# A change to a kernel

A Trainium2 kernel in raw Bass. Each change is traced through the code before it is run; then its result is given, and at the end why.

## The inputs

From the reference program:

~~~python
kernel_name = 'mk_audio_tower_d1_tok_audfeat512_r4_019199'
~~~

The reference program's inputs, by name, type and shape:

~~~text
x: float32 [128, 125, 128]
L0_tok_Wf: float32 [128, 128]
L0_tok_bf: float32 [128]
L0_tok_Wi: float32 [128, 128]
L0_tok_bi: float32 [128]
L0_tok_Wh: float32 [128, 128]
L0_tok_bh: float32 [128]
L0_attn_mask: bool [512, 512]
L0_attn_padding_mask: bool [4, 512]
L0_attn_wq: float32 [128, 128]
L0_attn_bq: float32 [128]
L0_attn_wk: float32 [128, 128]
L0_attn_bk: float32 [128]
L0_attn_wv: float32 [128, 128]
L0_attn_bv: float32 [128]
L0_attn_wg: float32 [128, 128]
L0_attn_bg: float32 [128]
L0_attn_wo: float32 [128, 128]
L0_attn_bo: float32 [128]
L0_attn_fc1_w: float32 [512, 128]
L0_attn_fc1_b: float32 [512]
L0_attn_fc2_w: float32 [128, 512]
L0_attn_fc2_b: float32 [128]
L0_attn_ln_ffn_g: float32 [512]
L0_attn_ln_ffn_b: float32 [512]
L0_attn_n0_g: float32 [128]
L0_attn_n0_b: float32 [128]
L0_attn_n1_g: float32 [128]
L0_attn_n1_b: float32 [128]
L0_ffn_router_w: float32 [64, 128]
L0_ffn_bias: float32 [64]
L0_ffn_shared_w_gate: float32 [2, 64, 128]
L0_ffn_shared_w_up: float32 [2, 64, 128]
L0_ffn_shared_w_down: float32 [2, 128, 64]
L0_ffn_w_gate: float32 [64, 64, 128]
L0_ffn_w_up: float32 [64, 64, 128]
L0_ffn_w_down: float32 [64, 128, 64]
~~~

## The kernel

This version passes the check below. Parts that the changes do not touch are left out, as marked.

~~~python
import concourse.bass as bass
from concourse import mybir
from contextlib import ExitStack
SEQS, T_IN, D = 128, 125, 128
T = T_IN + 1
GS = 4
GROUPS = SEQS // GS
N = GS * T
HEADS, KD = 8, 16
FC = 4
E, F = 64, 64
PAIRS = E // 2 + 1
# ... lines 13 to 36 stand in the diff
    fp32, f32r = mybir.dt.float32, mybir.dt.float32r
    bf16, fp16 = mybir.dt.bfloat16, mybir.dt.float16
# ... lines 39 to 41 left out
    with ctx:
# ... lines 43 to 46 left out
        def sem(name):
            return ctx.enter_context(nc.semaphore(name))
        whi = sb("whi", [128, 3, PAIRS * 128], f32r)
        wlo = sb("wlo", [128, 3, PAIRS * 128], f32r)
# ... lines 51 to 61 left out
        dmt = sb("dmt", [T, HEADS, T])
        dsum = sb("dsum", [T, HEADS])
        bdm = sb("bdm", [D, D])
        hm = sb("hm", [D, HEADS])
        keepm = sb("keepm", [D, N])
        before = sb("before", [T, T], bf16)
        all1 = sb("all1", [T, T], bf16)
        ones = sb("ones", [T, 1])
        mhalf = sb("mhalf", [T, GS * HEADS])
# ... lines 71 to 77 left out
        col = {n: cols[:, i:i + 1] for i, n in enumerate(
            ["bf", "bi", "bh", "bq", "bg", "bo", "n0_g", "n0_b", "n1_g", "n1_b", "fc2_b"])}
# ... lines 80 to 84 left out
        h0 = sb("h0", [D, N])
        bds = sb("bds", [D, GS * HEADS])
        a_small = sb("a_small", [T, 6, GS * HEADS])
# ... lines 88 to 90 left out
        b_sq = sb("b_sq", [D, 2, N])
        b_x1 = sb("b_x1", [D, N])
        b_mix = sb("b_mix", [D, N])
        hb = sb("hb", [D, N])
# ... lines 95 to 100 left out
        xh = sb("xh", [D, 2, N], f32r)
        xl = sb("xl", [D, 2, N], f32r)
        h1 = sb("h1", [D, 2, N])
# ... lines 104 to 111 left out
        FA = [bank("FA0"), bank("FA1")]
        FB = bank("FB")
        consts_in = sem("consts_in")
        stage_in = [sem(f"stage_in{i}") for i in range(FC)]
        setup_act, setup_dve, setup_pool, setup_pe = sem("setup_act"), sem("setup_dve"), sem("setup_pool"), sem("setup_pe")
# ... lines 117 to 122 stand in the diff
        block = ctx.enter_context(nc.Block())
        def seqs(t, lo=0):
            return t.rearrange("p (s t) -> p s t", t=T)[:, :, lo:T]
        tile = [ar[:, i, 0:N] for i in range(8)]
        zv = [FA[0][:, 0:GS * T_IN], FA[1][:, 0:GS * T_IN]]
        zs = [v.rearrange("p (s t) -> p s t", t=T_IN) for v in zv]
        body = lambda t: seqs(t, 1)
# ... lines 130 to 132 left out
        osq = ar[0:T, 1, :]
        heads = lambda t: t.rearrange("p (g k) -> p g k", k=KD)
        over_heads = lambda t: t.unsqueeze(2).to_broadcast([T, GS * HEADS, KD])
# ... lines 136 to 141 left out
        router_out = FB[0:T, 0:GS * E].rearrange("p (s e) -> p s e", e=E)
        chunks = [(k, c, min(512, PAIRS * 128 - c)) for k in range(3) for c in range(0, PAIRS * 128, 512)]
        const_loads = [
# ... lines 145 to 152 left out
            (cols[:, 6:7], w["n0_g"]), (cols[:, 7:8], w["n0_b"]), (cols[:, 8:9], w["n1_g"]), (cols[:, 9:10], w["n1_b"]),
            (cols[:, 10:11], w["fc2_b"]), (wfc1[:, :], w["fc1"]), (wfc2[:, :, :], w["fc2"]), (bfc1[:, :], w["fc1_b"]),
            (lng[:, :], w["lng"]), (lnb[:, :], w["lnb"]), (jmat[:, :], w["jmat"]), (wrt[:, :], w["router"]),
            (brt[:, :], w["rbias"].to_broadcast([T, E])), (before[:, :], w["before"]), (all1[:, :], w["all1"]),
            (pick[:, :], w["pick"]),
# ... lines 158 to 173 stand in the diff
            return g * SHARED
        @block.sync
        def _(sp):
# ... lines 177 to 179 left out
            for n, (k, c, width) in enumerate(chunks):
                if n >= FC:
                    sp.wait_ge(setup_act, n - FC + 1)
                    sp.wait_ge(setup_pool, n - FC + 1)
                sp.dma_start(ff[:, n % FC, 0:width], w["experts"][:, k, c:c + width]).then_inc(stage_in[n % FC], 16)
# ... lines 185 to 204 stand in the diff
            mm = nc.tensor.matmul
            def one_pass(outp, lhs, rhs, start=True, stop=True):
# ... lines 207 to 209 left out
            def variance(dst, sq, n, start=True, stop=True):
                for s in range(GS):
                    last = mm(dst[0:T, s:s + 1], sq[:, s * T:(s + 1) * T], nth[:, n:n + 1], start=start and s == 0,
                              stop=stop and s == GS - 1, skip_group_check=True)
                return last
            def spread(dst, rs):
                for s in range(GS):
                    last = mm(dst[:, s * T:(s + 1) * T], rs[:, s:s + 1].to_broadcast([T, 128]), ident[:, :],
                              start=True, stop=True, is_transpose=True)
                return last
            def stage_a(p, a):
                if p == 0:
                    pe.wait_ge(x_in, 16 * (a + 1))
                    if from_group(a, 1):
# ... lines 224 to 260 stand in the diff
                           start=s == 0, stop=False, skip_group_check=True)
                    for h in range(HEADS):
                        mm(FA[0][0:T, :].rearrange("p (s c) -> p s c", c=D)[:, :, h * KD:(h + 1) * KD], dmt[:, h, :],
                           kv[:, :, D + h * KD:D + (h + 1) * KD], start=False, stop=h == HEADS - 1, skip_group_check=True)
                    for s in range(GS):
# ... lines 266 to 277 stand in the diff
                if p == 0:
                    pe.wait_ge(a_dve, did(A_DVE, "r", b))
                    if from_group(b, 1):
# ... lines 281 to 293 stand in the diff
                        mm(FB[:, 0:N], wfc1[:, j * D:(j + 1) * D], b_x1[:, :], start=True, stop=True).then_inc(b_pe, 1)
                if p == 11:
                    pe.wait_ge(b_dve, did(B_DVE, "hs2", b))
                    mm(FB[:, 0:N], jmat[:, :], b_mix[:, :], start=True, stop=True).then_inc(b_pe, 1)
                if p == 13:
                    pe.wait_ge(b_act, did(B_ACT, "fsq1", b))
                    pe.wait_ge(b_dve, did(B_DVE, "c_3", b))
                    variance(FB, b_sq[:, 0, :], 1, start=True, stop=False)
                    variance(FB, b_sq[:, 1, :], 1, start=False, stop=False).then_inc(b_pe, 1)
                if p == 14:
# ... lines 304 to 341 stand in the diff
                        for earlier in range(s):
                            last = mm(FB[0:T, s * E:(s + 1) * E], all1[:, :], mask[:, earlier, :], start=first, stop=False,
                                      skip_group_check=True)
                            first = False
                        if s < GS:
                            last = mm(FB[0:T, s * E:(s + 1) * E], before[:, :], mask[:, s, :], start=first, stop=False,
# ... lines 348 to 354 stand in the diff
                    last.then_inc(b_pe, 1)
            def product(dst, kind, p, hi, lo, start, stop):
                cs = slice(p * 128, (p + 1) * 128)
# ... lines 358 to 360 left out
            def down(p, g, n, buf):
                pe.wait_ge(hl_done, n + 1)
# ... lines 363 to 373 stand in the diff
                            pe.wait_ge(b_pool, did(B_POOL, "xl", g))
                        if from_group(g, 1) or p >= 2:
                            pe.wait_ge(silu_done, n - 1)
                        product(PG[b2], 0, p, xh[:, par, :], xl[:, par, :], True, True).then_inc(gate_done, 1)
                        if p >= 1:
                            pe.wait_ge(prod_done, routed_before(g) + p)
                        elif from_group(g, 1):
                            pe.wait_ge(h_done, n)
                        product(PU, 1, p, xh[:, par, :], xl[:, par, :], True, True).then_inc(up_done, 1)
                        if p != SHARED:
                            if p == 0:
                                pe.wait_ge(b_dve, did(B_DVE, "gt_lo", g))
                            if from_group(g, 1) or p >= 1:
                                pe.wait_ge(h_done, n)
                            mm(PB[:, 0:N], pick[:, p * 128:(p + 1) * 128], gt[:, :], start=True, stop=True)\
                                .then_inc(spread_done, 1)
                        if p >= LAG:
# ... lines 391 to 400 stand in the diff
                last = mm(FB[:, 0:1], wfc2[:, j, :], lnb[:, j:j + 1], start=j == 0, stop=j == FC - 1)
# ... lines 402 to 405 left out
            pipeline(pe, one)
            for p in range(PAIRS - LAG, PAIRS):
                n = (GROUPS - 1) * PAIRS + p
                down(p, GROUPS - 1, n, n % 2)
# ... lines 410 to 497 stand in the diff
                        if p == 1 and from_group(g, 1):
                            act.wait_ge(h_done, n - 1)
# ... lines 500 to 511 stand in the diff
            act.wait_ge(consts_in, CONSTS)
            act.wait_ge(setup_dve, 7)
            pipeline(act, one)
            n = GROUPS * PAIRS - 1
            split_h(n, n % 2, True)
        @block.gpsimd
        def _(pool):
# ... lines 519 to 544 stand in the diff
                        if from_group(g, 1) or p >= 2:
# ... lines 546 to 555 stand in the diff
                                   whi[:, k, c:c + width].bitcast(fp32), ALU.subtract).then_inc(setup_pool, 1)
            pool.wait_ge(setup_dve, 7)
            pipeline(pool, one)
        @block.vector
        def _(dve):
            tt, ts, stt = dve.tensor_tensor, dve.tensor_scalar, dve.scalar_tensor_tensor
            add, sub, mul = ALU.add, ALU.subtract, ALU.mult
            def stage_a(p, a):
# ... lines 564 to 662 stand in the diff
                    after("den1")
                    stt(a_small[:, 3, :], a_small[:, 3, :], -1.0, a_small[:, 3, :], mul, ALU.max).then_inc(a_dve, 1)
                    after("den2")
# ... lines 666 to 682 stand in the diff
                    stt(r_t[:, :], FA[1][:, 0:N], col["bo"], tile[2], add, add).then_inc(a_dve, 1)
            def stage_b(p, b, par):
                def after(step):
                    dve.wait_ge(b_dve, did(B_DVE, step, b))
                def var_eps(i, pe_step, eps):
                    dve.wait_ge(b_pe, did(B_PE, pe_step, b))
# ... lines 689 to 700 stand in the diff
                    tt(b_mix[:, :], b_mix[:, :], ff_tile[2], add).then_inc(b_dve, 1)
                    after("hs1")
                    tt(b_mix[:, :], b_mix[:, :], ff_tile[3], add).then_inc(b_dve, 1)
                if p in (11, 12):
                    dve.wait_ge(b_pe, did(B_PE, "mean", b))
                    for j in (2 * (p - 11), 2 * (p - 11) + 1):
# ... lines 707 to 732 stand in the diff
                    dve.memset(carrier[:, 0:1], 0.0)
                    for s in range(GS):
                        last = dve.max(top[:, s, :], lg[:, s, 0:E])
# ... lines 736 to 742 stand in the diff
                        last = dve.match_replace(matched[:, s, :], top[:, s, :], lg[:, s, :], -BIG)
                    last.then_inc(b_dve, 1)
# ... lines 745 to 757 stand in the diff
                    after("keep")
                    tt(nrun[:, :], nrun[:, :], FB[0:T, GS * E:(GS + 1) * E], sub).then_inc(b_dve, 1)
# ... lines 760 to 764 left out
                    after("gk")
# ... lines 766 to 772 stand in the diff
                    dve.tensor_copy(gt[:, :], FB[:, 0:N]).then_inc(b_dve, 1)
                    after("gt_hi")
                    tt(gt[E:2 * E, :], FB[E:2 * E, 0:N], gt[E:2 * E, :], sub).then_inc(b_dve, 1)
# ... lines 776 to 786 stand in the diff
                        dve.wait_ge(up_done, n + 1)
                        if p != SHARED:
                            if from_group(g, 1) or p >= 1:
                                dve.wait_ge(h_done, n)
                            tt(t_t[:, :], s_t[:, b2, :], PU[:, 0:N], mul).then_inc(prod_done, 1)
                            dve.wait_ge(prod_done, routed_before(g) + p + 1)
                            dve.wait_ge(spread_done, routed_before(g) + p + 1)
                            if from_group(g, 1) or p >= 2:
                                dve.wait_ge(hl_done, n - 1)
                            tt(h_t[:, b2, :], t_t[:, :], PB[:, 0:N], mul).then_inc(h_done, 1)
                        else:
                            dve.wait_ge(hl_done, n - 1)
# ... lines 799 to 808 stand in the diff
            dve.memset(h0[:, :], 0.5).then_inc(setup_dve, 4)
# ... lines 810 to 819 left out
            tt(cb[:, :], FB[:, 0:1], col["fc2_b"], add).then_inc(setup_dve, 1)
            dve.wait_ge(setup_dve, SETUP_DVE + 1)
            pipeline(dve, one)
            finish(GROUPS - 1, (GROUPS - 1) % 2)
def kernel(**inputs):
# ... lines 825 to 833 left out
    experts = np.empty((128, 3, PAIRS * 128), f32)
    for kind, (routed, shared) in enumerate((("w_gate", "shared_w_gate"), ("w_up", "shared_w_up"))):
# ... lines 836 to 842 left out
    decay = np.log(f32(1) - f32(2) ** (f32(-5) - np.arange(HEADS, dtype=f32))).astype(f32)
    dm = np.where(diff[None] >= 0, np.exp(diff[None] * decay[:, None, None]), 0).astype(f32)
# ... lines 845 to 850 left out
    arrays = {
# ... lines 852 to 860 left out
        "n1_g": column(i["L0_attn_n1_g"]), "n1_b": column(i["L0_attn_n1_b"]),
# ... lines 862 to 869 left out
        "hm": np.where(head[:, None] == np.arange(HEADS)[None, :], scale, 0).astype(f32),
# ... lines 871 to 881 left out
~~~

## The check

Each version is built for the chip and then run in the instruction-level simulator with its race detector on. The run must end, and the outputs must be finite and agree with the reference within bounds. A version can fail by a data race, a semaphore race, a deadlock, NaN or inf, wrong values, a read of memory that it has not written, or a refusal by the build. The simulator fills memory that was never written with NaN and refuses most reads of bytes that still belong to an earlier tile.

## Change 1, to the kernel above

~~~diff
--- before.py
+++ after.py
@@ -13,24 +13,28 @@
 SHARED = PAIRS - 1
 TOP_K = 6
 CAPACITY = SEQS * T * TOP_K * 2 // E
+SHIFT = 10
+HAND_OVER = 21
 LAG = 2
 BIG = 3.0e38
 A_PE = ["zf_zi", "zh", "center", "var", "spread", "kv", "qg", "outer", "mix", "turn", "wo"]
-A_ACT = ["zf", "zi", "zh", "abs", "exps", "c", "sq", "q", "g", "osq"]
+A_ACT = ["zf", "zi", "zh", "abs", "exps", "sq", "c", "q", "g", "osq"]
 A_DVE = ["mf", "mi", "mh", "n2", "d", "e", "m", "nd", "rd", "mr", "dm", "em",
          "ti", "tf", "pp", "pn", "a", "b", "den", "pd", "r1", "r2", "mv1", "mv2", "val", "s", "h1", "h2", "h3", "h",
          "ve", "src", "kv", "bd", "bds", "mu", "oc", "den1", "den2", "den3", "den4", "ovar", "ove", "on", "og", "r"]
-A_POOL = ["rs", "ors"]
+A_POOL = ["rs", "ors0", "ors1", "ors2", "ors3"]
 B_PE = ["center0", "var0", "spread0", "fc1_0", "fc1_1", "fc1_2", "fc1_3", "mean", "var1a", "var1b", "spread1", "fc2",
         "center2", "var2", "spread2", "center3", "var3", "spread3", "router", "rank", "turn"]
-B_ACT = ["c0", "sq0", "hb", "hp0", "hp1", "hp2", "hp3", "gelu", "fsq0", "fsq1", "fsq2", "fsq3", "rsb",
-         "c2", "sq2", "c3", "sq3", "xh", "exp"]
+B_ACT = ["sq0", "c0", "hp0", "hp1", "hp2", "hp3", "gelu", "fsq0", "fsq1", "fsq2", "fsq3", "rsb",
+         "sq2", "c2", "sq3", "c3", "xh", "exp"]
 B_DVE = ["ve0", "t0", "x1", "hs0", "hs1", "hs2", "c_0", "c_1", "c_2", "c_3", "ve1", "r2a", "r2",
          "ve2", "y", "h1", "ve3", "xf", "lg", "top", "big", "match", "mask", "shift",
          "z", "em", "sum", "keep", "nrun", "tot", "inv", "gk", "gate", "gt_hi", "gt_lo"]
 B_POOL = ["rs0", "rs1", "rs2", "rs3", "xl"]
 def did(steps, step, g):
     return g * len(steps) + steps.index(step) + 1
+def real(g):
+    return 0 <= g < GROUPS if isinstance(g, int) else True
 def from_group(g, n):
     return g >= n if isinstance(g, int) else True
 def audio_tower_kernel(nc, x, w, out):
@@ -117,6 +121,7 @@
         x_in, out_done = sem("x_in"), sem("out_done")
         a_pe, a_act, a_dve, a_pool = sem("a_pe"), sem("a_act"), sem("a_dve"), sem("a_pool")
         b_pe, b_act, b_dve, b_pool = sem("b_pe"), sem("b_act"), sem("b_dve"), sem("b_pool")
+        hb_done = sem("hb_done")
         gate_done, up_done, spread_done, down_done = sem("gate_done"), sem("up_done"), sem("spread_done"), sem("down_done")
         silu_done, prod_done, h_done = sem("silu_done"), sem("prod_done"), sem("h_done")
         hh_done, hl_done, out_ready = sem("hh_done"), sem("hl_done"), sem("out_ready")
@@ -158,16 +163,16 @@
         ]
         CONSTS = 16 * len(const_loads)
         SETUP_DVE = 8
-        def pipeline(eng, body):
-            body(-2, False, False, True)
-            body(-1, False, True, True)
-            body(0, True, True, True)
-            with eng.Fori(1, GROUPS - 3, 2) as g:
-                body(g, True, True, True, 1)
-                body(g + 1, True, True, True, 0)
-            body(GROUPS - 3, True, True, True)
-            body(GROUPS - 2, True, True, False)
-            body(GROUPS - 1, True, False, False)
+        def pipeline(eng, one):
+            for g in range(-3, 1):
+                one(g, g % 2)
+            with eng.Fori(0, GROUPS // 2 - 2) as pair_of_groups:
+                one(pair_of_groups * 2 + 1, 1)
+                one(pair_of_groups * 2 + 2, 0)
+            for g in range(GROUPS - 3, GROUPS):
+                one(g, g % 2)
+        def a_part(p, g):
+            return (p - SHIFT, g + 3) if p >= SHIFT else (p - SHIFT + PAIRS, g + 2)
         def pairs_before(g):
             return g * PAIRS
         def routed_before(g):
@@ -185,20 +190,16 @@
             def load_x(a):
                 sp.wait_ge(a_pe, did(A_PE, "zh", a - 1))
                 sp.dma_start(xin[:, :], x[:, bass.ds(a * GS, GS), :].rearrange("p s t -> p (s t)")).then_inc(x_in, 16)
-            def store(g):
+            def store(g, par):
                 sp.wait_ge(out_ready, g + 1)
-                par = sp_par[0]
                 sp.dma_start(out[:, bass.ds(g * N, N)], h1[:, par, :]).then_inc(out_done, 16)
-            sp_par = [0]
-            def one(g, moe, stage_b, stage_a, par=None):
-                if stage_a and from_group(g, -1):
-                    load_x(g + 2)
-                if moe and from_group(g, 1):
-                    sp_par[0] = (1 - par) if par is not None else (g - 1) % 2
-                    store(g - 1)
+            def one(g, par):
+                if real(g - 1):
+                    store(g - 1, 1 - par)
+                if real(g + 3) and from_group(g + 3, 1):
+                    load_x(g + 3)
             pipeline(sp, one)
-            sp_par[0] = (GROUPS - 1) % 2
-            store(GROUPS - 1)
+            store(GROUPS - 1, (GROUPS - 1) % 2)
             sp.wait_ge(out_done, 16 * GROUPS)
         @block.tensor
         def _(pe):
@@ -224,37 +225,38 @@
                         pe.wait_ge(a_dve, did(A_DVE, "r", a - 1))
                     mm(zv[0], wtok[:, 0, :], xin[:, :], start=True, stop=True)
                     mm(zv[1], wtok[:, 1, :], xin[:, :], start=True, stop=True).then_inc(a_pe, 1)
-                if p == 2:
+                if p == 1:
                     pe.wait_ge(a_act, did(A_ACT, "zf", a))
                     mm(zv[0], wtok[:, 2, :], xin[:, :], start=True, stop=True).then_inc(a_pe, 1)
-                if p == 17:
+                if p == 16:
                     pe.wait_ge(a_dve, did(A_DVE, "h", a))
                     pe.wait_ge(a_act, did(A_ACT, "zh", a))
                     center(FA[0], h0[:, :]).then_inc(a_pe, 1)
-                if p == 18:
+                if p == 17:
                     pe.wait_ge(a_act, did(A_ACT, "sq", a))
                     variance(FA[1], tile[1], 0).then_inc(a_pe, 1)
-                if p == 20:
+                if p == 18:
                     pe.wait_ge(a_pool, did(A_POOL, "rs", a))
+                    pe.wait_ge(a_act, did(A_ACT, "c", a))
                     spread(FA[0], a_small[:, 1, 0:GS]).then_inc(a_pe, 1)
-                if p == 21:
+                if p == 19:
                     pe.wait_ge(a_dve, did(A_DVE, "src", a))
                     for s in range(GS):
                         last = mm(FA[s // 2][0:T, (s % 2) * 2 * D:(s % 2 + 1) * 2 * D], tile[2][:, s * T:(s + 1) * T],
                                   wkv[:, :], start=True, stop=True)
                     last.then_inc(a_pe, 1)
-                if p == 22:
+                if p == 20:
                     pe.wait_ge(a_dve, did(A_DVE, "kv", a))
                     mm(FA[0][:, 0:N], wqgo[:, 0, :], tile[2], start=True, stop=True)
                     mm(FA[1][:, 0:N], wqgo[:, 1, :], tile[2], start=True, stop=True).then_inc(a_pe, 1)
-                if p == 23:
+                if p == 21:
                     pe.wait_ge(a_act, did(A_ACT, "g", a))
                     for s in range(GS):
                         mm(FA[0][:, s * D:(s + 1) * D], kv[:, s, 0:D], kv[:, s, D:2 * D], start=True, stop=True)
                     for s in range(GS):
                         last = mm(FA[1][:, s:s + 1], kv[:, s, 0:D], ones[:, :], start=True, stop=True)
                     last.then_inc(a_pe, 1)
-                if p == 24:
+                if p == 22:
                     pe.wait_ge(a_dve, did(A_DVE, "bds", a))
                     for s in range(GS):
                         mm(FA[0][0:T, s * D:(s + 1) * D], tile[6][:, s * T:(s + 1) * T], bdv[:, s, :],
@@ -266,12 +268,12 @@
                         last = mm(FA[1][0:T, s * HEADS:(s + 1) * HEADS], tile[6][:, s * T:(s + 1) * T],
                                   bds[:, s * HEADS:(s + 1) * HEADS], start=True, stop=True)
                     last.then_inc(a_pe, 1)
-                if p == 30:
+                if p == 28:
                     pe.wait_ge(a_dve, did(A_DVE, "on", a))
                     for s in range(GS):
                         last = nc.tensor.transpose(FA[0][:, s * T:(s + 1) * T], oc[:, s * D:(s + 1) * D], ident[:, :])
                     last.then_inc(a_pe, 1)
-                if p == 31:
+                if p == 29:
                     pe.wait_ge(a_dve, did(A_DVE, "og", a))
                     mm(FA[1][:, 0:N], wqgo[:, 2, :], tile[1], start=True, stop=True).then_inc(a_pe, 1)
             def stage_b(p, b, par):
@@ -281,13 +283,13 @@
                         pe.wait_ge(b_dve, did(B_DVE, "gt_lo", b - 1))
                     center(FB, r_t[:, :]).then_inc(b_pe, 1)
                 if p == 1:
-                    pe.wait_ge(b_act, did(B_ACT, "sq0", b))
+                    pe.wait_ge(b_act, did(B_ACT, "c0", b))
                     variance(FB, b_sq[:, 0, :], 0).then_inc(b_pe, 1)
-                if p == 3:
+                if p == 2:
                     pe.wait_ge(b_pool, did(B_POOL, "rs0", b))
                     spread(FB, b_small[:, 1, 0:GS]).then_inc(b_pe, 1)
                 for j in range(FC):
-                    if p == 4 + j:
+                    if p == 3 + j:
                         pe.wait_ge(b_dve, did(B_DVE, "x1", b))
                         if j:
                             pe.wait_ge(b_act, did(B_ACT, f"hp{j - 1}", b))
@@ -304,38 +306,38 @@
                     pe.wait_ge(b_act, did(B_ACT, "fsq3", b))
                     variance(FB, b_sq[:, 0, :], 1, start=False, stop=False)
                     variance(FB, b_sq[:, 1, :], 1, start=False, stop=True).then_inc(b_pe, 1)
-                if p == 16:
+                if p == 15:
                     pe.wait_ge(b_pool, did(B_POOL, "rs1", b))
                     spread(FB, b_small[:, 3, 0:GS]).then_inc(b_pe, 1)
-                if p == 17:
+                if p == 16:
                     pe.wait_ge(b_act, did(B_ACT, "rsb", b))
                     for j in range(FC):
                         last = mm(FB[:, 0:N], wfc2[:, j, :], ff_tile[j], start=j == 0, stop=j == FC - 1)
                     last.then_inc(b_pe, 1)
-                if p == 18:
+                if p == 17:
                     pe.wait_ge(b_dve, did(B_DVE, "r2", b))
                     center(FB, b_mix[:, :]).then_inc(b_pe, 1)
+                if p == 18:
+                    pe.wait_ge(b_act, did(B_ACT, "c2", b))
+                    variance(FB, b_sq[:, 0, :], 0).then_inc(b_pe, 1)
                 if p == 19:
-                    pe.wait_ge(b_act, did(B_ACT, "sq2", b))
-                    variance(FB, b_sq[:, 0, :], 0).then_inc(b_pe, 1)
-                if p == 21:
                     pe.wait_ge(b_pool, did(B_POOL, "rs2", b))
                     spread(FB, b_small[:, 5, 0:GS]).then_inc(b_pe, 1)
-                if p == 22:
+                if p == 20:
                     pe.wait_ge(b_dve, did(B_DVE, "h1", b))
                     center(FB, h1[:, par, :]).then_inc(b_pe, 1)
-                if p == 23:
-                    pe.wait_ge(b_act, did(B_ACT, "sq3", b))
+                if p == 21:
+                    pe.wait_ge(b_act, did(B_ACT, "c3", b))
                     variance(FB, b_sq[:, 0, :], 0).then_inc(b_pe, 1)
-                if p == 25:
+                if p == 22:
                     pe.wait_ge(b_pool, did(B_POOL, "rs3", b))
                     spread(FB, b_small[:, 7, 0:GS]).then_inc(b_pe, 1)
-                if p == 27:
+                if p == 23:
                     pe.wait_ge(b_dve, did(B_DVE, "xf", b))
                     for s in range(GS):
                         last = mm(FB[0:T, s * E:(s + 1) * E], b_c[:, s * T:(s + 1) * T], wrt[:, :], start=True, stop=True)
                     last.then_inc(b_pe, 1)
-                if p == 28:
+                if p == 25:
                     pe.wait_ge(b_dve, did(B_DVE, "mask", b))
                     first = True
                     for s in range(GS + 1):
@@ -348,7 +350,7 @@
                                       skip_group_check=True)
                             first = False
                     last.then_inc(b_pe, 1)
-                if p == 31:
+                if p == 29:
                     pe.wait_ge(b_dve, did(B_DVE, "gate", b))
                     for s in range(GS):
                         last = nc.tensor.transpose(FB[:, s * T:(s + 1) * T], g2[:, s, :], ident[:, :])
@@ -363,11 +365,9 @@
                 if p == 0 and from_group(g, 1):
                     pe.wait_ge(out_ready, g)
                 product(ACC, 2, p, hh[:, buf, :], hl[:, buf, :], p == 0, p == SHARED).then_inc(down_done, 1)
-            def one(g, moe, with_b, with_a, par=None):
-                if par is None:
-                    par = g % 2
+            def one(g, par):
                 for p in range(PAIRS):
-                    if moe:
+                    if real(g):
                         n = pairs_before(g) + p
                         b2 = (par + p) % 2
                         if p == 0:
@@ -391,10 +391,11 @@
                             down(p - LAG, g, n - LAG, b2)
                         elif from_group(g, 1):
                             down(PAIRS + p - LAG, g - 1, n - LAG, b2)
-                    if with_b:
+                    if real(g + 1):
                         stage_b(p, g + 1, 1 - par)
-                    if with_a:
-                        stage_a(p, g + 2)
+                    q, a = a_part(p, g)
+                    if real(a):
+                        stage_a(q, a)
             pe.wait_ge(consts_in, CONSTS)
             pe.wait_ge(setup_dve, SETUP_DVE - 1)
             for j in range(FC):
@@ -410,88 +411,89 @@
         @block.scalar
         def _(act):
             go = nc.scalar.activation
-            def stage_a(p, a):
-                if p == 1:
+            def stage_a(p, early, a):
+                if p == 1 and early:
                     act.wait_ge(a_pe, did(A_PE, "zf_zi", a))
                     go(body(tile[0]), zs[0], ACT.Identity, bias=col["bf"]).then_inc(a_act, 1)
                     go(body(tile[1]), zs[1], ACT.Identity, bias=col["bi"]).then_inc(a_act, 1)
-                if p == 3:
+                if p == 2 and not early:
                     act.wait_ge(a_pe, did(A_PE, "zh", a))
                     go(body(tile[2]), zs[0], ACT.Identity, bias=col["bh"]).then_inc(a_act, 1)
+                if p == 3 and not early:
                     act.wait_ge(a_dve, did(A_DVE, "mi", a))
                     go(body(tile[0]), body(tile[0]), ACT.Abs)
                     go(body(tile[1]), body(tile[1]), ACT.Abs).then_inc(a_act, 1)
-                if p == 7:
+                if p == 6 and not early:
                     act.wait_ge(a_act, did(A_ACT, "abs", a))
                     act.wait_ge(a_dve, did(A_DVE, "em", a))
                     for t, sign in ((tile[0], -1.0), (tile[1], -1.0), (tile[5], 1.0), (tile[4], 1.0), (step_t[:, :], 1.0),
                                     (tile[7], 1.0), (tile[3], -1.0), (tile[2], 1.0)):
                         last = go(body(t), body(t), ACT.Exp, scale=sign)
                     last.then_inc(a_act, 1)
-                if p == 18:
+                if p == 17 and early:
                     act.wait_ge(a_pe, did(A_PE, "center", a))
+                    go(tile[1], FA[0][:, 0:N], ACT.Square).then_inc(a_act, 1)
                     go(tile[0], FA[0][:, 0:N], ACT.Copy).then_inc(a_act, 1)
-                    go(tile[1], FA[0][:, 0:N], ACT.Square).then_inc(a_act, 1)
-                if p == 23:
+                if p == 21 and early:
                     act.wait_ge(a_pe, did(A_PE, "qg", a))
                     go(tile[6], FA[0][:, 0:N], ACT.Identity, bias=col["bq"]).then_inc(a_act, 1)
                     go(tile[7], FA[1][:, 0:N], ACT.Silu, bias=col["bg"]).then_inc(a_act, 1)
-                if p == 26:
+                if p == 23 and not early:
                     act.wait_ge(a_dve, did(A_DVE, "oc", a))
                     go(osq, oc, ACT.Square).then_inc(a_act, 1)
             def center_square(pe_step, b):
                 act.wait_ge(b_pe, did(B_PE, pe_step, b))
+                go(b_sq[:, 0, :], FB[:, 0:N], ACT.Square).then_inc(b_act, 1)
                 go(b_c[:, :], FB[:, 0:N], ACT.Copy).then_inc(b_act, 1)
-                go(b_sq[:, 0, :], FB[:, 0:N], ACT.Square).then_inc(b_act, 1)
-            def stage_b(p, b, par):
-                if p == 1:
+            def stage_b(p, early, b, par):
+                if p == 1 and early:
                     center_square("center0", b)
-                    if from_group(b, 1):
-                        act.wait_ge(b_dve, did(B_DVE, "h1", b - 1))
-                    go(hb[:, :], h0[:, :], ACT.Identity, bias=col["n1_b"]).then_inc(b_act, 1)
                 for j in range(FC):
-                    if p == 5 + j:
+                    if p == 4 + j and early:
                         act.wait_ge(b_pe, did(B_PE, f"fc1_{j}", b))
                         go(ff_tile[j], FB[:, 0:N], ACT.Identity, bias=bfc1[:, j:j + 1]).then_inc(b_act, 1)
-                if p == 9:
+                if p == 8 and not early:
                     act.wait_ge(b_act, did(B_ACT, "hp3", b))
                     for j in range(FC):
                         last = go(ff_tile[j], ff_tile[j], ACT.Gelu)
                     last.then_inc(b_act, 1)
-                if p == 12:
+                if p == 12 and not early:
                     for j in (0, 1):
                         act.wait_ge(b_dve, did(B_DVE, f"c_{j}", b))
                         go(b_sq[:, j, :], ff_tile[j], ACT.Square).then_inc(b_act, 1)
-                if p == 13:
+                if p == 14 and early:
                     act.wait_ge(b_pe, did(B_PE, "var1a", b))
                     for j in (2, 3):
                         act.wait_ge(b_dve, did(B_DVE, f"c_{j}", b))
                         go(b_sq[:, j - 2, :], ff_tile[j], ACT.Square).then_inc(b_act, 1)
-                if p == 17:
+                if p == 16 and early:
                     act.wait_ge(b_pe, did(B_PE, "spread1", b))
                     go(b_mix[:, :], FB[:, 0:N], ACT.Copy).then_inc(b_act, 1)
-                if p == 19:
+                if p == 18 and early:
                     center_square("center2", b)
-                if p == 23:
+                if p == 21 and early:
                     center_square("center3", b)
-                if p == 26:
+                if p == 23 and not early:
                     act.wait_ge(b_dve, did(B_DVE, "xf", b))
                     if from_group(b, 2):
                         act.wait_ge(up_done, pairs_before(b - 1))
                     go(xh[:, par, :], b_c[:, :], ACT.Copy).then_inc(b_act, 1)
-                if p == 29:
+                if p == 25 and not early:
                     act.wait_ge(b_dve, did(B_DVE, "shift", b))
                     go(ee, ee, ACT.Exp).then_inc(b_act, 1)
+            def hand_over(a):
+                act.wait_ge(a_dve, did(A_DVE, "h", a))
+                if from_group(a, 1):
+                    act.wait_ge(b_dve, did(B_DVE, "h1", a - 1))
+                go(hb[:, :], h0[:, :], ACT.Identity, bias=col["n1_b"]).then_inc(hb_done, 1)
             def split_h(n, buf, has_down):
                 act.wait_ge(h_done, n + 1)
                 if has_down:
                     act.wait_ge(down_done, n - 1)
                 go(hh[:, buf, :], h_t[:, buf, :], ACT.Copy).then_inc(hh_done, 1)
-            def one(g, moe, with_b, with_a, par=None):
-                if par is None:
-                    par = g % 2
+            def one(g, par):
                 for p in range(PAIRS):
-                    if moe:
+                    if real(g):
                         n = pairs_before(g) + p
                         b2 = (par + p) % 2
                         act.wait_ge(gate_done, n + 1)
@@ -500,12 +502,19 @@
                         elif p != 1 and (from_group(g, 1) or p >= 2):
                             act.wait_ge(prod_done, routed_before(g) + p - 1)
                         go(s_t[:, b2, :], PG[b2][:, 0:N], ACT.Silu).then_inc(silu_done, 1)
-                        if from_group(g, 1) or p >= 1:
-                            split_h(n - 1, 1 - b2, from_group(g, 1) or p >= 3)
-                    if with_b:
-                        stage_b(p, g + 1, 1 - par)
-                    if with_a:
-                        stage_a(p, g + 2)
+                    q, a = a_part(p, g)
+                    if real(g + 1):
+                        stage_b(p, True, g + 1, 1 - par)
+                    if real(a):
+                        stage_a(q, True, a)
+                    if real(g) and (from_group(g, 1) or p >= 1):
+                        split_h(n - 1, 1 - b2, from_group(g, 1) or p >= 3)
+                    if real(g + 1):
+                        stage_b(p, False, g + 1, 1 - par)
+                    if real(a):
+                        stage_a(q, False, a)
+                    if p == HAND_OVER and real(g + 2):
+                        hand_over(g + 2)
             for n, (k, c, width) in enumerate(chunks):
                 act.wait_ge(stage_in[n % FC], 16 * (n // FC + 1))
                 go(whi[:, k, c:c + width], ff[:, n % FC, 0:width], ACT.Copy).then_inc(setup_act, 1)
@@ -519,26 +528,26 @@
             def power(sem_done, dst, src, width):
                 pool.tensor_tensor(dst, src, mhalf[:, 0:width], ALU.pow).then_inc(sem_done, 1)
             def stage_a(p, a):
-                if p == 19:
+                if p == 16:
                     pool.wait_ge(a_dve, did(A_DVE, "ve", a))
                     power(a_pool, a_small[:, 1, 0:GS], a_small[:, 0, 0:GS], GS)
-                if p == 27:
-                    pool.wait_ge(a_dve, did(A_DVE, "ove", a))
-                    power(a_pool, a_small[:, 5, :], a_small[:, 4, :], GS * HEADS)
+                for i in range(GS):
+                    if p == 23 + i:
+                        pool.wait_ge(a_dve, did(A_DVE, "ove", a))
+                        hs = slice(i * HEADS, (i + 1) * HEADS)
+                        power(a_pool, a_small[:, 5, hs], a_small[:, 4, hs], HEADS)
             def stage_b(p, b, par):
-                for i, at in enumerate((2, 15, 20, 24)):
+                for i, at in enumerate((0, 13, 17, 20)):
                     if p == at:
                         pool.wait_ge(b_dve, did(B_DVE, f"ve{i}", b))
                         power(b_pool, b_small[:, 2 * i + 1, 0:GS], b_small[:, 2 * i, 0:GS], GS)
-                if p == 26:
+                if p == 22:
                     pool.wait_ge(b_act, did(B_ACT, "xh", b))
                     pool.tensor_tensor(xl[:, par, :], b_c[:, :], xh[:, par, :].bitcast(fp32), ALU.subtract)\
                         .then_inc(b_pool, 1)
-            def one(g, moe, with_b, with_a, par=None):
-                if par is None:
-                    par = g % 2
+            def one(g, par):
                 for p in range(PAIRS):
-                    if moe:
+                    if real(g):
                         n = pairs_before(g) + p
                         b2 = (par + p) % 2
                         pool.wait_ge(hh_done, n + 1)
@@ -546,10 +555,11 @@
                             pool.wait_ge(down_done, n - 1)
                         pool.tensor_tensor(hl[:, b2, :], h_t[:, b2, :], hh[:, b2, :].bitcast(fp32), ALU.subtract)\
                             .then_inc(hl_done, 1)
-                    if with_b:
+                    if real(g + 1):
                         stage_b(p, g + 1, 1 - par)
-                    if with_a:
-                        stage_a(p, g + 2)
+                    q, a = a_part(p, g)
+                    if real(a):
+                        stage_a(q, a)
             for n, (k, c, width) in enumerate(chunks):
                 pool.wait_ge(setup_act, n + 1)
                 pool.tensor_tensor(wlo[:, k, c:c + width], ff[:, n % FC, 0:width],
@@ -564,99 +574,99 @@
                 def after(step):
                     dve.wait_ge(a_dve, did(A_DVE, step, a))
                 B = [body(t) for t in tile]
-                if p == 2:
+                if p == 1:
                     dve.wait_ge(a_act, did(A_ACT, "zf", a))
                     ts(B[3], B[0], 0.0, None, ALU.min).then_inc(a_dve, 1)
                     dve.wait_ge(a_act, did(A_ACT, "zi", a))
                     ts(B[4], B[1], 0.0, None, ALU.min).then_inc(a_dve, 1)
-                if p == 3:
+                if p == 2:
                     dve.wait_ge(a_act, did(A_ACT, "zh", a))
                     ts(B[5], B[2], 0.0, None, ALU.min).then_inc(a_dve, 1)
                     ts(B[6], B[2], 0.0, 2.0, ALU.max, mul).then_inc(a_dve, 1)
-                if p == 4:
+                if p == 3:
                     after("mi")
                     tt(B[3], B[4], B[3], sub).then_inc(a_dve, 1)
                     after("d")
                     tt(body(e_t[:, :]), B[3], B[5], add).then_inc(a_dve, 1)
-                if p == 5:
+                if p == 4:
                     after("e")
                     dve.tensor_tensor_scan(tile[4], keepm[:, :], e_t[:, :], 0.0, mul, ALU.max).then_inc(a_dve, 1)
                     after("n2")
                     ts(B[2], B[3], 0.0, None, ALU.min).then_inc(a_dve, 1)
                     after("nd")
                     ts(B[3], B[3], 0.0, None, ALU.max).then_inc(a_dve, 1)
-                if p == 6:
+                if p == 5:
                     after("rd")
                     tt(B[7], B[4], B[3], sub).then_inc(a_dve, 1)
                     tt(body(step_t[:, :]), seqs(tile[4])[:, :, 0:T_IN], B[4], sub).then_inc(a_dve, 1)
                     after("dm")
                     tt(B[4], body(e_t[:, :]), B[4], sub).then_inc(a_dve, 1)
-                if p == 8:
+                if p == 7:
                     dve.wait_ge(a_act, did(A_ACT, "exps", a))
                     ts(B[1], B[1], 1.0, None, add).then_inc(a_dve, 1)
                     ts(B[0], B[0], 1.0, None, add).then_inc(a_dve, 1)
                     after("ti")
                     stt(B[5], B[5], 1.0, B[1], add, mul).then_inc(a_dve, 1)
-                if p == 9:
+                if p == 8:
                     after("tf")
                     stt(B[6], B[6], 1.0, B[0], add, mul).then_inc(a_dve, 1)
                     tt(B[3], B[3], B[1], mul).then_inc(a_dve, 1)
-                if p == 10:
+                if p == 9:
                     tt(B[2], B[2], B[0], mul).then_inc(a_dve, 1)
                     after("b")
                     tt(B[3], B[3], B[2], add).then_inc(a_dve, 1)
                     after("den")
                     tt(B[2], B[3], B[5], mul).then_inc(a_dve, 1)
-                if p in (11, 12):
+                if p in (10, 11):
                     after("pd")
-                    half = B[2][:, (p - 11) * 2:(p - 11) * 2 + 2, :]
+                    half = B[2][:, (p - 10) * 2:(p - 10) * 2 + 2, :]
                     dve.reciprocal(half, half).then_inc(a_dve, 1)
-                if p == 13:
+                if p == 12:
                     after("r2")
                     tt(B[6], B[6], B[2], mul).then_inc(a_dve, 1)
                     after("mv1")
                     tt(B[6], B[6], B[3], mul).then_inc(a_dve, 1)
-                if p == 14:
+                if p == 13:
                     after("mv2")
                     tt(body(val_t[:, :]), B[6], B[4], mul).then_inc(a_dve, 1)
                     after("val")
                     dve.tensor_tensor_scan(tile[0], step_t[:, :], val_t[:, :], 0.0, mul, add).then_inc(a_dve, 1)
-                if p == 15:
+                if p == 14:
                     after("s")
                     tt(B[7], B[7], B[0], mul).then_inc(a_dve, 1)
                     after("h1")
                     tt(B[7], B[7], B[1], mul).then_inc(a_dve, 1)
-                if p == 16:
+                if p == 15:
                     after("h2")
                     tt(B[7], B[7], B[2], mul).then_inc(a_dve, 1)
                     after("h3")
                     if from_group(a, 1):
-                        dve.wait_ge(b_act, did(B_ACT, "hb", a - 1))
+                        dve.wait_ge(hb_done, a)
                     tt(body(h0[:, :]), B[7], B[5], mul).then_inc(a_dve, 1)
-                if p == 18:
+                if p == 17:
                     dve.wait_ge(a_pe, did(A_PE, "var", a))
                     ts(a_small[:, 0, 0:GS], FA[1][0:T, 0:GS], 1e-5, None, add).then_inc(a_dve, 1)
-                if p == 20:
+                if p == 18:
                     dve.wait_ge(a_pe, did(A_PE, "spread", a))
                     tt(tile[2], tile[0], FA[0][:, 0:N], mul).then_inc(a_dve, 1)
-                if p == 21:
+                if p == 19:
                     dve.wait_ge(a_pe, did(A_PE, "kv", a))
                     bias2 = bkv[:, :].unsqueeze(1).to_broadcast([T, 2, 2 * D])
                     for i in (0, 1):
                         last = tt(kv[:, 2 * i:2 * i + 2, :], FA[i][0:T, :].rearrange("p (s c) -> p s c", c=2 * D), bias2, add)
                     last.then_inc(a_dve, 1)
-                if p == 23:
+                if p == 21:
                     dve.wait_ge(a_pe, did(A_PE, "outer", a))
                     tt(bdv, FA[0][:, :].rearrange("p (s c) -> p s c", c=D),
                        bdm[:, :].unsqueeze(1).to_broadcast([D, GS, D]), mul).then_inc(a_dve, 1)
                     tt(bds[:, :].rearrange("p (s h) -> p s h", h=HEADS), FA[1][:, 0:GS].unsqueeze(2).to_broadcast([D, GS, HEADS]),
                        hm[:, :].unsqueeze(1).to_broadcast([D, GS, HEADS]), mul).then_inc(a_dve, 1)
-                if p == 24:
+                if p == 22:
                     dve.wait_ge(a_pe, did(A_PE, "mix", a))
                     dve.tensor_reduce(a_small[:, 2, :], heads(FA[0][0:T, :]), AX, add).then_inc(a_dve, 1)
                     after("mu")
                     stt(heads(oc), over_heads(a_small[:, 2, :]), -1.0 / KD, heads(FA[0][0:T, :]), mul, add).then_inc(a_dve, 1)
-                if p == 25:
+                if p == 23:
                     tt(a_small[:, 3, :].rearrange("p (s h) -> p s h", h=HEADS),
                        FA[1][0:T, 0:GS * HEADS].rearrange("p (s h) -> p s h", h=HEADS),
                        dsum[:, :].unsqueeze(1).to_broadcast([T, GS, HEADS]), add).then_inc(a_dve, 1)
@@ -666,17 +676,17 @@
                     ts(a_small[:, 3, :], a_small[:, 3, :], 1.0, None, ALU.max).then_inc(a_dve, 1)
                     after("den3")
                     stt(a_small[:, 3, :], a_small[:, 3, :], 1e-6, a_small[:, 3, :], mul, mul).then_inc(a_dve, 1)
-                if p == 26:
+                if p == 24:
                     dve.wait_ge(a_act, did(A_ACT, "osq", a))
                     dve.tensor_reduce(a_small[:, 2, :], heads(osq), AX, add).then_inc(a_dve, 1)
                     after("ovar")
                     stt(a_small[:, 4, :], a_small[:, 2, :], 1.0 / KD, a_small[:, 3, :], mul, add).then_inc(a_dve, 1)
-                if p == 30:
-                    dve.wait_ge(a_pool, did(A_POOL, "ors", a))
+                if p == 28:
+                    dve.wait_ge(a_pool, did(A_POOL, "ors3", a))
                     tt(heads(oc), heads(oc), over_heads(a_small[:, 5, :]), mul).then_inc(a_dve, 1)
                     dve.wait_ge(a_pe, did(A_PE, "turn", a))
                     tt(tile[1], tile[7], FA[0][:, 0:N], mul).then_inc(a_dve, 1)
-                if p == 32:
+                if p == 30:
                     dve.wait_ge(a_pe, did(A_PE, "wo", a))
                     if from_group(a, 1):
                         dve.wait_ge(b_pe, did(B_PE, "center0", a - 1))
@@ -689,12 +699,12 @@
                     ts(b_small[:, 2 * i, 0:GS], FB[0:T, 0:GS], eps, None, add).then_inc(b_dve, 1)
                 if p == 1:
                     var_eps(0, "var0", 1e-5)
-                if p == 3:
+                if p == 2:
                     dve.wait_ge(b_pe, did(B_PE, "spread0", b))
                     tt(b_x1[:, :], b_c[:, :], FB[:, 0:N], mul).then_inc(b_dve, 1)
                     after("t0")
                     ts(b_x1[:, :], b_x1[:, :], col["n0_g"], col["n0_b"], mul, add).then_inc(b_dve, 1)
-                if p == 10:
+                if p == 9:
                     dve.wait_ge(b_act, did(B_ACT, "gelu", b))
                     tt(b_mix[:, :], ff_tile[0], ff_tile[1], add).then_inc(b_dve, 1)
                     after("hs0")
@@ -707,26 +717,27 @@
                         tt(ff_tile[j], ff_tile[j], FB[:, 0:N], sub).then_inc(b_dve, 1)
                 if p == 14:
                     var_eps(1, "var1b", 1e-6)
-                if p == 17:
+                if p == 16:
                     dve.wait_ge(b_pe, did(B_PE, "fc2", b))
                     tt(b_mix[:, :], b_mix[:, :], FB[:, 0:N], mul).then_inc(b_dve, 1)
                     after("r2a")
                     stt(b_mix[:, :], b_mix[:, :], cb[:, :], b_x1[:, :], add, add).then_inc(b_dve, 1)
+                if p == 18:
+                    var_eps(2, "var2", 1e-5)
                 if p == 19:
-                    var_eps(2, "var2", 1e-5)
-                if p == 21:
                     dve.wait_ge(b_pe, did(B_PE, "spread2", b))
                     tt(b_x1[:, :], b_c[:, :], FB[:, 0:N], mul).then_inc(b_dve, 1)
                     after("y")
+                    dve.wait_ge(hb_done, b + 1)
                     if from_group(b, 2):
                         dve.wait_ge(out_done, 16 * (b - 1))
                     stt(h1[:, par, :], b_x1[:, :], col["n1_g"], hb[:, :], mul, add).then_inc(b_dve, 1)
-                if p == 23:
+                if p == 21:
                     var_eps(3, "var3", 1e-5)
-                if p == 25:
+                if p == 22:
                     dve.wait_ge(b_pe, did(B_PE, "spread3", b))
                     tt(b_c[:, :], b_c[:, :], FB[:, 0:N], mul).then_inc(b_dve, 1)
-                if p == 27:
+                if p == 23:
                     dve.wait_ge(b_pe, did(B_PE, "router", b))
                     tt(lg[:, :, 0:E], router_out, brt[:, :].unsqueeze(1).to_broadcast([T, GS, E]), add).then_inc(b_dve, 1)
                     after("lg")
@@ -736,7 +747,7 @@
                     last.then_inc(b_dve, 1)
                     after("top")
                     dve.memset(top[:, :, TOP_K:8], BIG).then_inc(b_dve, 1)
-                if p == 28:
+                if p == 24:
                     after("big")
                     dve.memset(carrier[:, 1:2], 0.0)
                     for s in range(GS):
@@ -745,13 +756,13 @@
                     after("match")
                     tt(mask[:, :, :], matched[:, :, 0:E], lg[:, :, 0:E], ALU.not_equal).then_inc(b_dve, 1)
                     tt(ee, lg[:, :, 0:E], per_seq(top[:, :, 0]), sub).then_inc(b_dve, 1)
-                if p == 29:
+                if p == 26:
                     dve.wait_ge(b_act, did(B_ACT, "exp", b))
                     dve.tensor_reduce(b_small[:, 0, 4:8], ee, AX, add).then_inc(b_dve, 1)
                     tt(gk, ee, mask[:, :, :], mul).then_inc(b_dve, 1)
                     after("em")
                     dve.tensor_reduce(b_small[:, 1, 4:8], gk, AX, add).then_inc(b_dve, 1)
-                if p == 30:
+                if p == 27:
                     dve.wait_ge(b_pe, did(B_PE, "rank", b))
                     stt(ee, router_out, float(CAPACITY), nrun[:, :].unsqueeze(1).to_broadcast([T, GS, E]), sub, ALU.is_lt)\
                         .then_inc(b_dve, 1)
@@ -766,7 +777,7 @@
                     for half in (0, 1):
                         last = tt(g2[:, :, half * E:(half + 1) * E], gk, per_seq(b_small[:, 3, 4:8]), mul)
                     last.then_inc(b_dve, 1)
-                if p == 32:
+                if p == 31:
                     dve.wait_ge(b_pe, did(B_PE, "turn", b))
                     if from_group(b, 1):
                         dve.wait_ge(spread_done, b * SHARED)
@@ -776,11 +787,9 @@
             def finish(g, par):
                 dve.wait_ge(down_done, pairs_before(g + 1))
                 tt(h1[:, par, :], h1[:, par, :], ACC[:, 0:N], add).then_inc(out_ready, 1)
-            def one(g, moe, with_b, with_a, par=None):
-                if par is None:
-                    par = g % 2
+            def one(g, par):
                 for p in range(PAIRS):
-                    if moe:
+                    if real(g):
                         n = pairs_before(g) + p
                         b2 = (par + p) % 2
                         dve.wait_ge(silu_done, n + 1)
@@ -799,10 +808,11 @@
                             stt(h_t[:, b2, :], s_t[:, b2, :], 0.5, PU[:, 0:N], mul, mul).then_inc(h_done, 1)
                         if p == LAG - 1 and from_group(g, 1):
                             finish(g - 1, 1 - par)
-                    if with_b:
+                    if real(g + 1):
                         stage_b(p, g + 1, 1 - par)
-                    if with_a:
-                        stage_a(p, g + 2)
+                    q, a = a_part(p, g)
+                    if real(a):
+                        stage_a(q, a)
             dve.memset(e_t[:, :], 0.0)
             dve.memset(step_t[:, :], 0.0)
             dve.memset(val_t[:, :], 0.5)
~~~

### Trace

1. The diff, in order.
 - Constants `SHIFT = 10` and `HAND_OVER = 21`; `sq`/`c` swapped in A_ACT and B_ACT; `hb` dropped from B_ACT; `ors` split into four; helper `real` added.
 - New semaphore `hb_done`.
 - `pipeline` runs g=-3..31; `a_part` offsets stage A by ten steps.
 - SP: `store` comes before `load_x(g+3)`.
 - PE: most stage steps renumbered (FA0, FA1, FB); three stage B variance waits move to `c0`, `c2` and `c3`, and a `c` wait precedes stage A's spread.
 - ACT: stages split into early and late around `split_h`; Square precedes Copy; `hand_over` writes `hb`.
 - Pool: power steps move earlier and `ors` becomes four slices of 8 columns.
 - DVE: steps renumbered, `h` waits on `hb_done`, `h1` waits on `hb_done`, and `gt` is written at p=31.

2. Loop ranges. GROUPS=32. The prologue is -3, -2, -1, 0; the Fori has 14 trips giving g=1..28; the tail is 29, 30, 31. At g=28 the dynamic a is 31, so `a*GS` is 124 and the slice ends at 128, in bounds. `real` cuts a=32 at g=29 and the negative groups. -3 % 2 is 1, so parity alternates without a break.

3. Stage A placement. PAIRS=33: group a runs q=0..22 in iteration a-3 at p=10..32, then q=23..32 in iteration a-2 at p=0..9. The next group's q=0 falls at p=10 and still waits for `r` of a-1, so the `ar` tiles, FA0 and FA1 are not shared by two live groups. `r` (q=30) lands at p=7 of iteration a-2; `center0` reads it in iteration a-1. Its overwrite waits on `center0` of a-1, issued at p=0 of the same iteration as that write.

4. Counts against the lists. B_ACT has 18 names; increments are 2 (center0), 4, 1, 4, 1, 2, 2, 1, 1 = 18. A_POOL has 5: one `rs` plus four `ors`. A_ACT keeps 10, issued as sq then c. A_DVE and B_DVE keep their order. No printed `did` still asks for `hb` or `ors`.

5. Could PE overwrite a PSUM bank while ACT still copies it? In stage B both Square and Copy read FB, and variance writes FB; it now waits on `c0`, `c2`, `c3`, the later increment. In stage A variance waits only on `sq`, but it writes FA1 while the Copy reads FA0: different banks. The spread into FA0 has the added `pe.wait_ge(a_act, did(A_ACT, "c", a))`. The Trainium skill (PSUM page) makes bank and quadrant the unit of collision, and none of these pairs that share one is left without a wait. DVE's `src` reads tile[0] after spread, so after `c`.

6. `hb` and `h0`. hand_over(a) runs at iteration a-2, p=21, waits for `h` of a (iteration a-3, p=25) and for `h1` of a-1 (iteration a-2, p=19). The next `h`, group a+1, waits `hb_done >= a+1`, which covers hand-overs 0..a. `h1(b)` waits `hb_done >= b+1`, met in iteration b-2. First trips: hand_over(0) at g=-2 skips the h1 wait; `h` of group 1 at g=-2, p=25 waits for 1. Thus `hb` is overwritten only after its reader, and `h0` only after its copy. PE's read of `h0` precedes through `r`. Whether a left-out name aliases `hb` is not visible; the printed allocation is its own.

7. Does the Pool placement form a cycle? Pool's hl at slot k needs hh(k), issued by ACT at k+1 after the early steps. Hence an ACT early step at p must not need Pool's stage at p-1 or later.
 - rs0: Pool 0 waits ve0 (DVE 1) from var0 (PE 1) from c0 (ACT 1 early). Its user is PE 2; the next dependent early ACT step is p=4.
 - rs1: Pool 13, DVE 14, fsq3 at ACT 14 early; early use at ACT 16.
 - rs2: Pool 17, DVE 18, ACT 18 early; early use at 21.
 - rs3: Pool 20, DVE 21, ACT 21 early; used by PE 22, then late ACT 23.
 - Stage A rs: Pool p=26, DVE p=27; early use at ACT p=31.
 - xl: Pool 22 waits xh at ACT 23 late, immediately behind split_h(22), which Pool's hl(22) needs anyway.
 DVE's h at k+1 needs only hl(k-1), already issued by Pool. No cycle closes.

8. Iteration seam. At p=1, `finish` needs down(32) on PE 1, which needs hl(32), fed by ACT p=0 late. Pool slot 32 precedes slot 0's rs0 and ors0. ors0 at q=23 (p=0) waits `ove` at q=24 (p=1), which needs osq, ACT p=0 late, which needs `oc` at DVE p=32 before. Closed. The four `ors` slices cover columns 0..31, and DVE waits for `ors3`.

9. Is `gt` overwritten too early at p=31? DVE waits `spread_done >= b*32`; spreads of iteration b-1 are p=0..31, all 32, and PE issues spread 31 at the head of step 31. p=32 is SHARED and reads no `gt`. The transpose at PE 29 needs `gate`, DVE 27, after DVE's last FB read there. This closes on the counted wait.

10. Late stage B on ACT: `exp` at 25 waits `shift` from DVE 24, used at DVE 26. PE 25 rank waits `mask` (DVE 24), after `lg` has read FB. xh for b=2 waits `up_done >= 33`, all reads by group 0. `b_c` is refilled only after center0, which PE issues behind its wait on `xl`.

11. SP. load_x(a) waits zh of a-1, issued one iteration before. store(g-1) ahead needs finish at p=1, which does not need x of g+3. load_x begins at a=1 at g=-2, as before; group 0's load is among left-out lines. `h1` waits `out_done >= 16*(b-1)`, covering store b-2, and store b-1 is issued only after `finish` on DVE, past that wait, so two stores cannot mix counts.

12. Forecast. No fault was found. The riskiest access is the long-lived `hb`, closed by `dve.wait_ge(hb_done, b + 1)` and the `h1` wait in `hand_over`; next is the early `gt` write, closed by `spread_done`. The residual risk is a missed queue cycle or a left-out alias. A pass is expected.

Verdict before the run: it passes the check (chance of passing: 85 in 100).

### Result

The version passed the check.

## Why change 1 passed

A near version failed with a data race:

~~~text
PsumBankConflict: PSUM bank conflict (core 0): PE WRITE(FA0) and the earlier Activation READ(FA0) both use PSUM bank 5, partitions 0-31, and nothing orders them: the earlier instruction is Activation instruction #42 and engine PE is only synchronized with Activation instructions through #41.
Prior Instruction I-4543 : ACT Activation out=[dt.float32@ar_set:[[4096, 128], [1, 504]]] in=[dt.float32@FA0_set:[[512, 128], [1, 504]], 0, 1, 0] func=ActivationFunctionType.Copy  update:S[a_act]++1
[cut]
~~~

From that version to this one (the hunks that bear on the fault; 8 others are left out):

~~~diff
--- before.py
+++ after.py
@@ -236,4 +238,5 @@
                 if p == 18:
                     pe.wait_ge(a_pool, did(A_POOL, "rs", a))
+                    pe.wait_ge(a_act, did(A_ACT, "c", a))
                     spread(FA[0], a_small[:, 1, 0:GS]).then_inc(a_pe, 1)
                 if p == 19:
~~~

The easiest place to break was the bank of FA0 between two readers on ACT and the next PE write. The change issues Square before Copy, so `sq` no longer implies that the Copy has finished. The stage A variance waits on `sq` only and writes FA1, which is safe. The spread then writes FA0, the bank the Copy reads. For the first groups, before Pool's `hh_done` waits begin, its other wait, on Pool's `rs`, leads back through `ve` and `var` only to `sq`. The line that keeps it right is `pe.wait_ge(a_act, did(A_ACT, "c", a))`.

The near version lacked that line. Its message names PE WRITE(FA0) against an ACT Copy that reads FA0, writes `ar_set` and increments `a_act`, with PE synchronized only through #41 while the Copy is #42. Square #41 and Copy #42 match the order in `stage_a`; the PE write is likely the spread. The message supplies the ordering rule, and the Trainium skill's PSUM page says engines must be kept apart per bank and quadrant.

Eight further hunks between the near version and this one are not printed. `h0` is rewritten earlier than before the change, and `hand_over` with `hb_done` keeps `hb` and `h0` ordered. The near run does not test that part.

On a chip. No chip run of this version is shown, and a pass in the simulator leaves that open.

The trace in hindsight. The forecast was right. Step 5 decided it: it separates the FA1 variance from the FA0 spread and names the added `c` wait.

Step 3 holds on recount: `center0` of group b=g+1 is issued in iteration b-1, so for a-1 it is iteration a-2, which is the iteration of the write. Step 11 is wrong in "at g=-2, as before": the old code first called `load_x(1)` at g=-1, because `from_group(g, -1)` excluded g=-2, and the new code calls it at g=-2. The slip does not touch the verdict, since the load still waits for `zh` of group 0.

Step 2's 14 trips, step 4's 18 names and step 6's counts recount correctly. Steps 6 and 11 set aside left-out lines, the possible alias of `hb` and the load of group 0; the pass settles both for the simulator, along with the queue cycles of steps 7 and 8.

To carry over. When two reads of one PSUM bank on an engine are reordered and each increments the semaphore, check that every later writer of that bank waits for the read that is now last, and not for the one that used to be.
